# A change to a kernel

A Trainium2 kernel in raw Bass. Each change is traced through the code before it is run; then its result is given, and at the end why.

## The inputs

From the reference program:

~~~python
kernel_name = 'mk_flamingo_gated_d2_seqx_r8_9032a4'
~~~

The reference program's inputs, by name, type and shape:

~~~text
x: float32 [64, 64, 256]
ctx_2048: float32 [64, 64, 256]
g_xattn: float32 [2]
g_ffn: float32 [2]
L0_xattn_Wq: float32 [64, 64]
L0_xattn_bq: float32 [64]
L0_xattn_Wk: float32 [64, 64]
L0_xattn_bk: float32 [64]
L0_xattn_Wv: float32 [64, 64]
L0_xattn_bv: float32 [64]
L0_xattn_Wo: float32 [64, 64]
L0_xattn_bo: float32 [64]
L0_ffn_gate_w: float32 [256, 8]
L0_ffn_w_gate_up: float32 [8, 256, 1024]
L0_ffn_w_down: float32 [8, 512, 256]
L0_ffn_shared_gate_up: float32 [256, 1024]
L0_ffn_shared_down: float32 [512, 256]
L1_xattn_w_input: float32 [8, 32, 32]
L1_xattn_b_input: float32 [8, 32]
L1_xattn_w_a: float32 [8, 32, 32]
L1_xattn_b_a: float32 [8, 32]
L1_xattn_a_param: float32 [256]
L1_ffn_W1: float32 [1024, 256]
L1_ffn_W2: float32 [256, 1024]
L1_ffn_W3: float32 [1024, 256]
~~~

## The kernel

This version passes the check below. Parts that the changes do not touch are left out, as marked.

~~~python
import itertools
from contextlib import ExitStack
import numpy as np
import concourse.bass as bass
from concourse import mybir
F32 = mybir.dt.float32
F32R = mybir.dt.float32r
I32 = mybir.dt.int32
U32 = mybir.dt.uint32
ACT = mybir.ActivationFunctionType
ALU = mybir.AluOpType
AX_X = mybir.AxisListType.X
P = 128
BATCH, CH, D = 64, 64, 256
TILES = BATCH * CH // P
HEADS, DH = 8, 8
UNITS, UH = 4, 4
EXPERTS, FF = 8, 512
FF2 = 1024
GROUP = 512
GT = GROUP // P
GROUPS = BATCH * CH // GROUP
EPS = 1e-5
RING = 4
REGION = BATCH * CH + P
# ... lines 26 to 31 left out
ROUTE_AT = {name: (sum(size for _, size in ROUTE_SIZES[:n]), own) for n, (name, own) in enumerate(ROUTE_SIZES)}
# ... lines 33 to 43 left out
def wait_count(eng, sem, count):
    if not (isinstance(count, int) and count <= 0):
        eng.wait_ge(sem, count)
def wait_alone(eng):
    eng.nop(nofuse=True)
def attention(nc, dram, x, ident, tanh_gain):
# ... lines 50 to 52 left out
    MAX_ROWS = slice(3, P, 16)
    PEEL_FIRST, PEEL_LAST = (-3, -2, -1, 0, 1), tuple(range(26, 34))
    with ExitStack() as ctx:
        def sb(name, shape, dt=F32):
            return ctx.enter_context(nc.sbuf_tensor(name, shape, dt))
        def ps(name, shape, dt=F32):
            return ctx.enter_context(nc.psum_tensor(name, shape, dt))
        def sem(name):
            return nc.alloc_semaphore(name)
        w_in = sb("w_in", [P, 5, P])
        w_out = sb("w_out", [P, P])
        bias = sb("bias", [P, 6])
        rope = sb("rope", [P, 2, D])
# ... lines 66 to 68 left out
        ones_rows = sb("ones_rows", [2 * HEADS, 2, D], F32R)
# ... lines 70 to 82 left out
        turned_bias = {a: sb(f"{a}_turned_bias", [P, D]) for a in "qk"}
        bare = {a: sb(f"{a}_bare", [P, D]) for a in "qk"}
# ... lines 85 to 87 left out
        k_st = [sb(f"k_st{r}", [P, UNITS, D], F32R) for r in range(RING)]
# ... lines 89 to 98 left out
        s_ps = [ps(f"s_ps{r}", [P, 2, 2, D]) for r in range(2)]
        st_ps = ps("st_ps", [P, 2, 2, D])
# ... lines 101 to 107 stand in the diff
        m_stacked = [sem(f"m_stacked{r}") for r in range(RING)]
        names = ("values_cleared q_first_cleared q_cleared k_cleared ones_made zeros_made ones_set tanh_ready half_set bias_turned "
                 "value_bias_made bias_summed bias_ready w_high_made w_low_made "
# ... lines 111 to 116 left out
        s = {name: sem(name) for name in names}
        def steps(eng, body, before_loop=None, after_first=None):
            for n in PEEL_FIRST:
                body(n, n, 0)
                if n == -2 and after_first:
                    after_first()
            if before_loop:
                before_loop()
            with eng.Fori(0, (PEEL_LAST[0] - PEEL_FIRST[-1] - 1) // RING) as i:
                for c in range(PEEL_FIRST[-1] + 1, PEEL_FIRST[-1] + 1 + RING):
                    body(i * RING + c, c, i)
            for n in PEEL_LAST:
                body(n, n, 0)
        def there(n, c, k):
            return not isinstance(n, int) or 0 <= n + k < TILES
        def uses(c, i, k):
            return i + (c + k) // RING + 1
        def x_row(n):
            return x[:, n, :] if isinstance(n, int) else x[:, bass.ds(n, 1), :]
        def like_row(n, t):
            return t[:] if isinstance(n, int) else t[:].rearrange("p (o t) -> p o t", o=1)
        def later(p, lag):
            return (p - lag) // STEPS, (p - lag) % STEPS
        block = ctx.enter_context(nc.Block())
        @block.sync
# ... lines 142 to 163 stand in the diff
                    sp.dma_start(c_in[r][:], ctx_rows[bass.ds(n + 4, 1), :, :] if not isinstance(n, int)
                                 else ctx_rows[n + 4:n + 5, :, :]).then_inc(c_loaded[r], 16)
                if there(n, c, 2):
                    r = (c + 2) % RING
# ... lines 168 to 175 left out
                if there(n, c, 0):
                    r = c % RING
                    sp.wait_ge(s["m_taken"], n + 1)
                    sp.dma_start(q_st[r][MAX_ROWS, :, :].bitcast(F32), m_rows[:, :].bitcast(F32)).then_inc(m_stacked[r], 16)
                if there(n, c, 2):
                    r = (c + 2) % RING
# ... lines 182 to 184 left out
                            .then_inc(q_stacked[r], 16)
# ... lines 186 to 191 stand in the diff
                    sp.wait_ge(s["k_high"], n + 4)
                    wait_alone(sp)
                    for t in range(2):
                        sp.dma_start(k_st[r][t:P:4, :, :].bitcast(F32), part["k"][:, 0, :].bitcast(F32))\
# ... lines 196 to 201 left out
        def _(pool):
# ... lines 203 to 228 left out
            def parts_of(a, n, c, i, k):
# ... lines 230 to 235 left out
                if there(n, c, k - 1):
                    pool.wait_ge({"q": q_stacked, "k": k_stacked}[a][(c + k - 1) % RING],
# ... lines 238 to 241 left out
                nc.gpsimd.tensor_tensor(part[a][:, 1, :], whole[a][:], part[a][:, 0, :].bitcast(F32),
                                        ALU.subtract).then_inc(s[a + "_split"], 1)
            def clear_rest():
                for r in range(1, RING):
                    nc.gpsimd.memset(q_st[r][:].bitcast(F32), 0.0).then_inc(s["q_cleared"], 1)
            def body(n, c, i):
                if there(n, c, 3):
                    pool.wait_ge(c_loaded[(c + 3) % RING], 16 * uses(c, i, 3))
# ... lines 250 to 263 stand in the diff
                    nc.gpsimd.tensor_tensor(row, row, like_row(n, y_sb), ALU.add).then_inc(s["y_free"], 1)
            steps(pool, body)
        @block.vector
        def _(dve):
            def clear_values(rings):
                for r in rings:
                    nc.vector.memset(v_st[r][:], 0.0).then_inc(s["values_cleared"], 1)
# ... lines 271 to 300 stand in the diff
                nc.vector.tensor_tensor(roped[a][:].rearrange("p a t -> p (a t)"), misc[:],
                                        rope[:].rearrange("p a t -> p (a t)"), ALU.mult).then_inc(s[a + "_roped"], 1)
            def split_max(n, c):
                dve.wait_ge(s["max_taken"], (n + 1) * STEPS)
                wait_count(dve, s["m_turned"], n)
                rows = row_max[c % 2][:].rearrange("p (j v) -> p j v", j=UH)
                m = m_parts[:].rearrange("p (j l v) -> p j l v", j=UH, l=2)
                nc.vector.tensor_scalar(m[:, :, 0, :].bitcast(F32R), rows, -1.0, None, ALU.mult).then_inc(s["m_high"], 1)
                dve.wait_ge(s["m_high"], n + 1)
                nc.vector.scalar_tensor_tensor(out=m[:, :, 1, :].bitcast(F32R), in0=rows, scalar=-1.0,
                                               in1=m[:, :, 0, :], op0=ALU.mult, op1=ALU.subtract).then_inc(s["m_split"], 1)
# ... lines 312 to 318 left out
            def normalize_out(tile, b):
# ... lines 320 to 322 left out
                nc.vector.reciprocal(o_rcp[:].unsqueeze(2), o[:, :, DH:DH + 1]).then_inc(s["rcp_ready"], 1)
# ... lines 324 to 331 left out
            def body(n, c, i):
                for p in range(STEPS):
# ... lines 334 to 336 left out
                        take_max(n, c, p)
# ... lines 338 to 344 stand in the diff
                        normalize_out(n - 1, 0)
# ... lines 346 to 351 stand in the diff
                dve.wait_ge(s["tanh_ready"], 1)
# ... lines 353 to 359 stand in the diff
            nc.scalar.activation(tanh_gain[:], gains[:], ACT.Tanh).then_inc(s["tanh_ready"], 1)
            def body(n, c, i):
                for p in range(STEPS):
# ... lines 363 to 370 left out
                    if p == 1 and there(n, c, 0):
                        act.wait_ge(s["m_turned"], n + 1)
                        if there(n, c, -1):
                            act.wait_ge(m_stacked[(c - 1) % RING], 16 * uses(c, i, -1))
# ... lines 375 to 389 left out
                    if p == 7 and there(n, c, 2):
# ... lines 391 to 395 left out
                        nc.scalar.copy(v_st[r][:, :, :, 0:DH],
                                       misc[:, 0:2 * P].rearrange("p (a h d) -> p a h d", a=2, d=DH))\
                            .then_inc(s["v_stored"], 1)
# ... lines 399 to 405 stand in the diff
                for t in range(2):
                    for k, (w, part_of) in enumerate(((w_high, high), (w_low, high), (w_high, low))):
                        last = nc.tensor.matmul(misc[:, t * D:(t + 1) * D], w[:, at + t, :], part_of[a][:],
                                                start=(k == 0), stop=(k == 2))
                last.then_inc(s[a + "_projected"], 1)
            def scores(c, p):
                r = (c + 1) % RING
                for half_ in range(2):
                    for at in range(2):
                        u, j = (2 * p + at) // UH, (2 * p + at) % UH
                        rows = slice(32 * j, 32 * j + 32)
                        yield (s_ps[p % 2][:, at, half_, :], q_st[r][rows, u, half_ * P:(half_ + 1) * P],
                               k_st[r][rows, u, :])
            def scores_turned(c, k, t):
                r = (c + k) % RING
                for half_ in range(2):
                    for at in range(2):
                        u, j = (2 * t + at) // UH, (2 * t + at) % UH
                        rows = slice(32 * j, 32 * j + 32)
                        yield (st_ps[:, at, half_, :], k_st[r][rows, u, half_ * P:(half_ + 1) * P], q_st[r][rows, u, :])
            def score_step(n, c, i, p):
# ... lines 427 to 429 left out
                if turned:
                    if t == 0:
                        pe.wait_ge(m_stacked[(c + k) % RING], 16 * uses(c, i, k))
                    wait_count(pe, s["exp_done"], STEPS * (n + k) + t)
                    wait_alone(pe)
                if plain:
                    if p == 0:
# ... lines 437 to 443 stand in the diff
                        for out, w, moving in of[at:at + 2]:
                            last = nc.tensor.matmul(out, w, moving, start=True, stop=True)
                        if of and at == 2:
# ... lines 447 to 462 left out
            def turn_out(b):
                for half_, u in ((h, u) for h in range(2) for u in range(2)):
                    at = (2 * half_ + u) * P
# ... lines 466 to 468 left out
            def body(n, c, i):
# ... lines 470 to 544 left out
def experts(nc, dram, x, ident, tanh_gain, xs, ys, result_at, shares, attn, half_rotated, flow, w13):
    CHUNKS = FF // P
    PIECE = 2 * FF
    ROUTER = EXPERTS
    PIECES = 3 * (EXPERTS + 1)
    SLOT = 2 * 3 * PIECE
    XT_RING, XN_RING = 3, 4
# ... lines 552 to 554 left out
    with ExitStack() as ctx:
        def sb(name, shape, dt=F32):
            return ctx.enter_context(nc.sbuf_tensor(name + "_moe", shape, dt))
        def ps(name, shape, dt=F32):
            return ctx.enter_context(nc.psum_tensor(name + "_moe", shape, dt))
        def sem(name):
            return nc.alloc_semaphore(name + "_moe")
        consts = sb("consts", [P, ROUTE_CONSTS])
        def const(name):
            at, size = ROUTE_AT[name]
            return consts[:, at:at + size]
        up_to_mask = const("up_to").rearrange("p (a b) -> p a b", b=ROUTER)
        tri = sb("tri", [P, P])
        ones = sb("ones", [P, P])
        zeros = sb("zeros", [P, D])
        w_all = sb("w_all", [P, 3, 2, 3, PIECE], F32R)
# ... lines 571 to 578 stand in the diff
        rstd = sb("rstd", [P, GT])
        shift = sb("shift", [P, GT])
# ... lines 581 to 586 left out
        xt_hi, xt_lo = ([sb(name, [P, 2, GROUP], F32R), *late]
# ... lines 588 to 594 left out
        chosen = sb("chosen", [P, GT, ROUTER])
        chosen_logits = sb("chosen_logits", [P, GT, ROUTER])
        pair_sum = sb("pair_sum", [P, GT])
# ... lines 598 to 605 stand in the diff
        both_sum = sb("both_sum", [P, TILES])
        start = sb("start", [P, ROUTER])
# ... lines 608 to 612 left out
        slots = sb("slots", [P, 2, TILES], U32)
        counts = sb("counts", [P, ROUTER])
        over = sb("over", [P, ROUTER, TILES])
        tiles_of = sb("tiles_of", [P, ROUTER])
        up_to = sb("up_to", [P, ROUTER, ROUTER])
# ... lines 618 to 623 stand in the diff
        live = sb("live", [P, ROUTER])
        last_use = sb("last_use", [P, ROUTER])
# ... lines 626 to 628 left out
        ROW, NEED, WHERE = range(3)
# ... lines 630 to 634 left out
        batch_mask = sb("batch_mask", [P, 2])
# ... lines 636 to 642 left out
        t_ps = [ps(f"t_ps{r}", [P, GROUP]) for r in range(2)]
        rank_ps = t_ps[1][:, 0:GT * ROUTER].rearrange("p (t e) -> p t e", e=ROUTER)
        total_ps = t_ps[1][:, GT * ROUTER:(GT + 1) * ROUTER]
        consts_in, zeros_set, filled = sem("consts_in"), sem("zeros_set"), sem("filled")
        piece_in = [sem(f"piece_in{r}") for r in range(2)]
        piece_brought = [sem(f"piece_brought{r}") for r in range(2)]
        sent = [sem(f"sent{r}") for r in range(XN_RING)]
        rows_loaded = [sem(f"rows_loaded{r}") for r in range(4)]
        y_stored = [sem(f"y_stored{r}") for r in range(4)]
        context_in = [sem(f"context_in{r}") for r in range(2)]
        w2_in, w2_stored = sem("w2_in"), sem("w2_stored")
        w13_in = [sem(f"w13_in{r}") for r in range(2)]
        s = {name: sem(name) for name in
# ... lines 656 to 662 stand in the diff
        r2 = {name: sem("r_" + name) for name in
              "turned hi_taken lo_taken gate_done up_done silu_done product_done h_turned h_high h_low "
              "down_done y_taken butterflies w13_high w13_low".split()}
        pooling = {name: sem("pool_" + name) for name in
# ... lines 667 to 675 left out
        def there(n, k):
            return not isinstance(n, int) or 0 <= n + k < NT
        def uses(c, i, k):
            return i + (c + k) // 4 + 1
        def looked_up(eng, what, n, low, high):
            at = tab[0:1, what, n:n + 1] if isinstance(n, int) else tab[0:1, what, bass.ds(n, 1)]
            return eng.value_load(at, min_val=low, max_val=high)
        block = ctx.enter_context(nc.Block())
# ... lines 684 to 690 stand in the diff
                    sp.wait_ge(s["first_split"], 1)
                sp.dma_start(stage[p % 2][:], dram["experts"][0, p]).then_inc(piece_in[p % 2], 16)
            for p in range(3, 6):
                sp.wait_ge(s["w_split"], max(p - 1, 3))
                sp.dma_start(stage[p % 2][:], dram["experts"][p // 3, p % 3]).then_inc(piece_in[p % 2], 16)
            sp.wait_ge(zeros_set, 1)
            for b in range(8):
                at = EXPERTS * REGION + b * P
                sp.dma_start(xs[at:at + P, :], zeros[:]).then_inc(filled, 16)
            sp.wait_ge(s["fill_ready"], 1)
            for e in range(EXPERTS):
                at = sp.value_load(fill_tab[0:1, e:e + 1], min_val=e * REGION, max_val=e * REGION + REGION - P)
                sp.dma_start(xs[bass.ds(at, P), :], zeros[:]).then_inc(filled, 16)
# ... lines 704 to 707 left out
            def load(n, c):
                at = looked_up(sp, ROW, n, 0, EXPERTS * REGION + 7 * P)
# ... lines 710 to 715 left out
            def body(n, c, i):
# ... lines 717 to 724 left out
                if there(n, -1):
                    sp.wait_ge(r2["y_taken"], n)
                    rows = ys[(n - 1) * P:n * P, :] if isinstance(n, int) else ys[bass.ds((n - 1) * P, P), :]
# ... lines 728 to 732 left out
        def _(pool):
# ... lines 734 to 777 left out
            def rotate():
# ... lines 779 to 783 left out
                for n, span in enumerate((1, 2, 4)):
                    src = w2[n % 2].rearrange("p (a two b) d -> p a two (b d)", two=2, b=span)
                    dst = w2[1 - n % 2].rearrange("p (a two b) d -> p a two (b d)", two=2, b=span)
# ... lines 787 to 826 left out
        def _(act):
            def high_of(j):
                for kc in range(2):
                    act.wait_ge(s["turned"], 2 * j + kc + 1)
                    if j >= XT_RING:
                        act.wait_ge(s["up_done"], CHUNKS * (j - XT_RING + 1))
                    nc.scalar.copy(xt_hi[j % XT_RING][:, kc, :], t_ps[kc][:]).then_inc(s["hi_taken"], 1)
            def norm_of(j):
# ... lines 835 to 837 left out
                for t in range(GT):
                    last = nc.scalar.activation(xn[j % XN_RING][:, t, :], x[:, GT * j + t, :], ACT.Identity,
                                                bias=shift[:, t:t + 1], scale=rstd[:, t:t + 1])
                last.then_inc(s["xn_ready"], 1)
# ... lines 842 to 847 stand in the diff
            first_high(0)
            norm_of(0)
# ... lines 850 to 857 stand in the diff
                    n = CHUNKS * g + m
                    act.wait_ge(s["product_done"], n + 1)
                    wait_count(act, s["down_done"], n + 1 - CHUNKS)
                    nc.scalar.copy(h_hi[:, m, :], h_all[m % 2][:]).then_inc(s["hi_done"], 1)
                for m in range(CHUNKS):
# ... lines 863 to 868 left out
                    if m == 1 and g + 2 < GROUPS:
                        norm_of(g + 2)
                    if m == 2 and g + 1 < GROUPS:
                        lead_of(g + 1)
# ... lines 873 to 878 stand in the diff
                    wait_count(act, r2["up_done"], n)
                    nc.scalar.copy(t_hi[(c + 1) % 2], t_ps[0][:, 0:D]).then_inc(r2["hi_taken"], 1)
                if there(n, -1):
                    act.wait_ge(r2["h_turned"], n)
                    act.wait_ge(r2["down_done"], n)
                    nc.scalar.copy(ht_hi, t_ps[1][:]).then_inc(r2["h_high"], 1)
# ... lines 885 to 888 left out
                if there(n, -1):
                    act.wait_ge(r2["down_done"], n + 1)
                    if there(n, -5):
                        act.wait_ge(y_stored[(c - 1) % 4], 16 * uses(c, i, -5))
# ... lines 893 to 898 left out
        def _(dve):
            def stats_of(j):
                for t in range(GT):
                    last = nc.vector.bn_stats(stats[:, t, :], x[:, GT * j + t, :])
                last.then_inc(s["stats_raw"], 1)
                dve.wait_ge(s["stats_raw"], j + 1)
                wait_count(dve, s["eps_added"], j)
                wait_alone(dve)
                for t in range(GT):
                    last = nc.vector.bn_aggr(mean_var[:, t, :], stats[:, t, :])
                last.then_inc(s["stats_done"], 1)
# ... lines 910 to 933 left out
            def choose(j):
# ... lines 935 to 938 left out
                nc.vector.tensor_tensor(level[:], two.to_broadcast(wide), one.to_broadcast(wide), ALU.is_ge)\
                    .then_inc(s["levels_made"], 1)
                dve.wait_ge(s["levels_made"], j + 1)
                nc.vector.tensor_tensor(level[:], level[:], above[:], ALU.subtract).then_inc(s["levels_less"], 1)
                dve.wait_ge(s["levels_less"], j + 1)
                nc.vector.tensor_tensor(level[:].rearrange("p t a b -> p t (a b)"),
                                        level[:].rearrange("p t a b -> p t (a b)"),
                                        const("earlier").unsqueeze(1).to_broadcast([P, GT, ROUTER * ROUTER]), ALU.mult)\
                    .then_inc(s["levels_masked"], 1)
                dve.wait_ge(s["levels_masked"], j + 1)
                nc.vector.tensor_tensor(above[:], above[:], level[:], ALU.add).then_inc(s["above_added"], 1)
                dve.wait_ge(s["above_added"], j + 1)
                nc.vector.tensor_reduce(place[:], above[:], AX_X, ALU.add).then_inc(s["placed"], 1)
# ... lines 952 to 969 stand in the diff
                dve.wait_ge(s["ranked"], j + 1)
                row_of = row_all[:, at, :]
                nc.vector.tensor_tensor(row_of, rank_ps, chosen[:], ALU.mult).then_inc(s["rows_made"], 1)
                dve.wait_ge(s["rows_made"], j + 1)
                nc.vector.tensor_reduce(pair[:, 0, :], row_of, AX_X, ALU.max)
                nc.vector.tensor_reduce(row_sum[:], row_of, AX_X, ALU.add).then_inc(s["rows_summed"], 1)
# ... lines 976 to 981 left out
                nc.vector.tensor_scalar(slots[:, :, at], pair[:], -1.0, None, ALU.add).then_inc(s["slots_ready"], 1)
# ... lines 983 to 997 left out
            def add(g):
                dve.wait_ge(s["down_done"], CHUNKS * (g + 1))
                rows = x[:, GT * g:GT * g + GT, :]
# ... lines 1001 to 1078 left out
            def weigh():
                dve.wait_ge(pooling["exp_done"], 1)
                nc.vector.tensor_reduce(total[:], weight_t[:], AX_X, ALU.add).then_inc(pooling["totalled"], 1)
# ... lines 1082 to 1086 left out
            def spread():
                dve.wait_ge(pooling["turned_back"], 1)
                wide = [P, 2 * TILES, 2, RH // 2]
                nc.vector.tensor_tensor(attn[:].rearrange("p n a (b h) -> p (n a) b h", b=2),
                                        t_ps[0][:, 0:TILES * RH].rearrange("p (q h) -> p q h", h=RH // 2).unsqueeze(2)
# ... lines 1092 to 1103 stand in the diff
            first_low(0)
            low_of(0)
# ... lines 1106 to 1111 left out
            dve.wait_ge(s["taken_set"], 1)
# ... lines 1113 to 1151 left out
            def body(n, c, i):
# ... lines 1153 to 1182 left out
        def _(pe):
            def turn(j):
                pe.wait_ge(s["xn_ready"], j + 1)
                wait_count(pe, s["lo_taken"], 2 * j)
                wait_count(pe, s["logits_ready"], j)
                wait_count(pe, s["rows_made"], j - 1)
                for kc in range(2):
                    for t in range(GT):
# ... lines 1191 to 1219 stand in the diff
                for bank, base, before, done in ((g_ps, 0, "silu_done", "gate_done"),
                                                 (u_ps, FF, "product_done", "up_done")):
                    wait_count(pe, s[before], n - 1)
                    at = base + m * P
                    for t, (kc, w, b) in enumerate((kc, w, b) for kc in range(2) for w, b in ((0, 0), (1, 0), (0, 1))):
# ... lines 1225 to 1227 left out
            def down(g, m):
# ... lines 1229 to 1231 left out
                for t in range(GT):
                    for a, (h, w) in enumerate(((h_hi, 0), (h_hi, 1), (h_lo, 0))):
# ... lines 1234 to 1236 left out
                                                stop=(m == CHUNKS - 1 and a == 2), skip_group_check=True)
# ... lines 1238 to 1252 stand in the diff
                        down(g - 1, m + 2)
                    if m == 2 and g + 2 < GROUPS:
# ... lines 1255 to 1257 left out
                    if m == 3 and g + 1 < GROUPS:
                        rank(g + 1)
# ... lines 1260 to 1266 stand in the diff
            pe.wait_ge(s["product_done"], CHUNKS * GROUPS)
            def body(n, c, i):
# ... lines 1269 to 1271 left out
                if there(n, 1):
                    pe.wait_ge(rows_loaded[(c + 1) % 4], 16 * uses(c, i, 1))
                    wait_count(pe, r2["lo_taken"], n + 1)
# ... lines 1275 to 1327 left out
def gate_and_ffn(nc, dram, x, ident, tanh_gain, ys, result_at, shares, attn, half_rotated, w13, out):
# ... lines 1329 to 1332 left out
    with ExitStack() as ctx:
        def sb(name, shape, dt=F32):
            return ctx.enter_context(nc.sbuf_tensor(name + "_tail", shape, dt))
        def ps(name, shape, dt=F32):
            return ctx.enter_context(nc.psum_tensor(name + "_tail", shape, dt))
        def sem(name):
            return nc.alloc_semaphore(name + "_tail")
# ... lines 1340 to 1345 left out
        ones = sb("ones", [P, 1])
# ... lines 1347 to 1350 left out
        bias = sb("bias", [P, 2, 2])
# ... lines 1352 to 1369 left out
        xt_hi = [sb(f"xt_hi{r}", [P, 2, GROUP], F32R) for r in range(2)]
        xt_lo = [sb(f"xt_lo{r}", [P, 2, GROUP], F32R) for r in range(2)]
# ... lines 1372 to 1381 left out
        t_ps = ps("t_ps", [P, 2, GROUP])
# ... lines 1383 to 1412 left out
        def _(sp):
# ... lines 1414 to 1417 left out
            rows = dram["ctx_2048"][0:BATCH, :, :].rearrange("(n b) c t -> (b c) n t", b=2)
# ... lines 1419 to 1579 left out
            def stats_of(k, j):
                if k == "gate":
                    dve.wait_ge(s["combined"], 2 * GT * (j + 1))
                else:
                    dve.wait_ge(s["updated"], j + 1)
                for t in range(GT):
                    last = nc.vector.bn_stats(stats[k][:, t, :], x[:, GT * j + t, :])
                last.then_inc(norm[k]["stats_raw"], 1)
                dve.wait_ge(norm[k]["stats_raw"], j + 1)
                wait_count(dve, norm[k]["eps_added"], j)
                wait_alone(dve)
                for t in range(GT):
                    last = nc.vector.bn_aggr(mean_var[k][:, t, :], stats[k][:, t, :])
                last.then_inc(norm[k]["stats_done"], 1)
# ... lines 1594 to 1735 left out
        def _(pe):
# ... lines 1737 to 1768 left out
            def products(st, m):
                n = number["ffn", st, m]
                wait_bank(pe, n)
                xt = xt_hi[st % 2], xt_lo[st % 2]
                for bank, base, done in ((g_ps, 0, "first_done"), (u_ps, FF2, "second_done")):
                    at = base + m * P
# ... lines 1775 to 1839 left out
def program(nc, dram, out):
    with ExitStack() as ctx:
# ... lines 1842 to 1849 left out
        ys = nc.dram_tensor("sorted_results", (TILES_MAX * P, D), F32, kind="Internal").ap()
# ... lines 1851 to 1853 left out
            def sb(name, shape):
                return early.enter_context(nc.sbuf_tensor(name + "_moe", shape, F32R))
            flow = ([sb(f"xt_hi{r}", [P, 2, GROUP]) for r in (1, 2)], [sb(f"xt_lo{r}", [P, 2, GROUP]) for r in (1, 2)],
                    sb("h_hi", [P, FF // P, GROUP]), sb("h_lo", [P, FF // P, GROUP]))
        w13 = [ctx.enter_context(nc.sbuf_tensor(f"w13_{part}", [P, 2, 2 * FF2], F32R)) for part in ("hi", "lo")]
# ... lines 1859 to 1861 left out
def layouts(a):
# ... lines 1863 to 1898 left out
    for gate, w in enumerate((a["L1_xattn_w_input"], a["L1_xattn_w_a"])):
        for h in range(8):
            at = h % 4 * 32
# ... lines 1902 to 1907 left out
    out["router"] = a["L0_ffn_gate_w"].reshape(2, P, EXPERTS).transpose(1, 0, 2)
    one_each = np.ones((EXPERTS, EXPERTS), np.float32)
    e = np.arange(EXPERTS)
    route = {"earlier": np.tril(one_each, -1).ravel(), "up_to": np.tril(one_each).ravel(),
             "taken": e * (REGION // P) + 1 / P, "first_row": e * REGION + 1, "whole_tiles": np.arange(TILES) * P,
# ... lines 1913 to 1918 stand in the diff
    import concourse.bacc as bacc
# ... lines 1920 to 1922 left out
    dram = {name: nc.dram_tensor(f"in_{name}", v.shape, mybir.dt.from_np(v.dtype), kind="ExternalInput").ap()
# ... lines 1924 to 1928 left out
~~~

## The check

Each version is built for the chip and then run in the instruction-level simulator with its race detector on. The run must end, and the outputs must be finite and agree with the reference within bounds. A version can fail by a data race, a semaphore race, a deadlock, NaN or inf, wrong values, a read of memory that it has not written, or a refusal by the build. The simulator fills memory that was never written with NaN and refuses most reads of bytes that still belong to an earlier tile. The race detector takes semaphore waits and drains, with what follows from them, as order. Queue order serves between TensorE's matmuls and transposes, except in the row-tile case below; on another engine it does not order a compute instruction's write after an earlier compute instruction's read, whatever the distance. It also counts as data races, when nothing orders them, two engines on one PSUM bank and 32-partition quadrant, reads included; two matmuls from different row tiles of one tiling mode into one bank and quadrant; and two Pool instructions in which different Q7 cores both read or both write the same 16 partitions, the cores being counted from each operand's start partition. A wait on an engine's compute instruction covers its earlier compute instructions. Most reads of SBUF or PSUM bytes last written under another tensor's name are refused, padding included.

## Change 1, to the kernel above

~~~diff
--- before.py
+++ after.py
@@ -101,7 +101,8 @@
         o_ps = ps("o_ps", [P, 2, D])
         misc = ps("misc", [P, 512])
         consts_in, more_consts_in = sem("consts_in"), sem("more_consts_in")
-        x_first_in, x_rest_in, ones_in = sem("x_first_in"), sem("x_rest_in"), sem("ones_in")
+        ones_in = [sem(f"ones_in{r}") for r in range(RING)]
+        x_loaded = [sem(f"x_loaded{r}") for r in range(RING)]
         c_loaded = [sem(f"c_loaded{r}") for r in range(RING)]
         q_stacked = [sem(f"q_stacked{r}") for r in range(RING)]
         k_stacked = [sem(f"k_stacked{r}") for r in range(RING)]
@@ -142,22 +143,24 @@
         def _(sp):
             rows = dram["x"].rearrange("(n b) c t -> (b c) n t", b=2)
             ctx_rows = dram["ctx_2048"].rearrange("(n b) c t -> n (b c) t", b=2)
+            def set_ones(r):
+                sp.wait_ge(s["k_cleared"], r + 1)
+                sp.dma_start(k_st[r][MAX_ROWS, :, :].bitcast(F32), ones_rows[:, :, :].bitcast(F32)).then_inc(ones_in[r], 16)
             sp.dma_start(c_in[0][:], ctx_rows[0:1, :, :]).then_inc(c_loaded[0], 16)
+            for dst, src in ((w_in[:], dram["w_in"]), (rope[:], dram["rope"]), (bias[:], dram["bias"])):
+                sp.dma_start(dst, src).then_inc(consts_in, 16)
+            sp.dma_start(x[:, 0, :], rows[:, 0, :]).then_inc(x_loaded[0], 16)
             sp.dma_start(c_in[1][:], ctx_rows[1:2, :, :]).then_inc(c_loaded[1], 16)
-            for dst, src in ((w_in[:], dram["w_in"]), (bias[:], dram["bias"]), (rope[:], dram["rope"])):
-                sp.dma_start(dst, src).then_inc(consts_in, 16)
-            sp.dma_start(x[:, 0:4, :], rows[:, 0:4, :]).then_inc(x_first_in, 16)
+            sp.dma_start(x[:, 1, :], rows[:, 1, :]).then_inc(x_loaded[1], 16)
             for dst, src in ((gains[:], dram["gains"]), (ident[:], dram["ident"]), (w_out[:], dram["w_out"])):
                 sp.dma_start(dst, src).then_inc(more_consts_in, 16)
             sp.wait_ge(s["ones_made"], 1)
             sp.wait_ge(s["zeros_made"], 1)
-            for r in range(RING):
-                sp.wait_ge(s["k_cleared"], r + 1)
-                sp.dma_start(k_st[r][MAX_ROWS, :, :].bitcast(F32), ones_rows[:, :, :].bitcast(F32)).then_inc(ones_in, 16)
+            set_ones(0)
             def body(n, c, i):
-                if isinstance(n, int) and n == -2:
-                    for t in range(4, TILES, 14):
-                        sp.dma_start(x[:, t:t + 14, :], rows[:, t:t + 14, :]).then_inc(x_rest_in, 16)
+                if there(n, c, 5):
+                    sp.dma_start(x_row(n + 5), rows[:, n + 5, :] if isinstance(n, int) else rows[:, bass.ds(n + 5, 1), :])\
+                        .then_inc(x_loaded[(c + 5) % RING], 16)
                 if there(n, c, 4) and not (isinstance(n, int) and n == -3):
                     r = c % RING
                     wait_count(sp, s["v_projected"], n + 1)
@@ -186,6 +189,9 @@
                     sp.wait_ge(s["q_split"], n + 3)
                     sp.dma_start(q_st[r][1:P:4, :, :].bitcast(F32), part["q"][:, 1, :].bitcast(F32))\
                         .then_inc(q_stacked[r], 16)
+                if isinstance(n, int) and n == -2:
+                    for r in range(1, RING):
+                        set_ones(r)
                 if there(n, c, 3):
                     r = (c + 3) % RING
                     wait_count(sp, s["st_scored"], STEPS * n)
@@ -250,14 +256,14 @@
                     split_input("k", n + 3, c_in[(c + 3) % RING])
                 if there(n, c, 2):
                     parts_of("q", n, c, i, 2)
+                if isinstance(n, int) and n == -2:
+                    clear_rest()
                 if there(n, c, 3):
                     normalize(n, 3)
                 if isinstance(n, int) and n == -3:
                     pool.wait_ge(s["bias_summed"], 2)
                 if there(n, c, 3):
                     parts_of("k", n, c, i, 3)
-                if isinstance(n, int) and n == -3:
-                    clear_rest()
                 if there(n, c, -2):
                     pool.wait_ge(s["y_taken"], n - 1)
                     row = x_row(n - 2)
@@ -271,30 +277,32 @@
                 dve.wait_ge(s["values_cleared"], rings[-1] + 1)
                 for r in rings:
                     nc.vector.memset(v_st[r][:, :, :, DH:DH + 1], 1.0).then_inc(s["ones_set"], 1)
-            def stats_of(n, k):
+            def stats_of(n, c, i, k):
                 wait_count(dve, s["stats_done"], n + k)
+                dve.wait_ge(x_loaded[(c + k) % RING], 16 * uses(c, i, k))
                 nc.vector.bn_stats(stats[:], x_row(n + k)).then_inc(s["stats_raw"], 1)
                 dve.wait_ge(s["stats_raw"], n + k + 1)
                 wait_count(dve, s["xn_ready"], n + k)
                 wait_alone(dve)
                 nc.vector.bn_aggr(mean_var[:], stats[:]).then_inc(s["stats_done"], 1)
+            def clear_keys(rings):
+                for r in rings:
+                    nc.vector.memset(k_st[r][:].bitcast(F32), 0.0).then_inc(s["k_cleared"], 1)
+            nc.vector.memset(ones_rows[:].bitcast(F32), 1.0).then_inc(s["ones_made"], 1)
+            clear_keys((0,))
             nc.vector.memset(q_st[0][:].bitcast(F32), 0.0).then_inc(s["q_first_cleared"], 1)
-            nc.vector.memset(ones_rows[:].bitcast(F32), 1.0).then_inc(s["ones_made"], 1)
-            for r in range(RING):
-                nc.vector.memset(k_st[r][:].bitcast(F32), 0.0).then_inc(s["k_cleared"], 1)
             dve.wait_ge(consts_in, 3 * 16)
             nc.vector.tensor_copy(w_high[:], w_in[:, 0:4, :]).then_inc(s["w_high_made"], 1)
             dve.wait_ge(s["w_high_made"], 1)
             nc.vector.tensor_tensor(w_low[:], w_in[:, 0:4, :], w_high[:].bitcast(F32), ALU.subtract)\
                 .then_inc(s["w_low_made"], 1)
-            for n, (a, at) in enumerate((("k", 2), ("q", 0))):
-                nc.vector.tensor_scalar(bare[a][:], rope[:, 0, :], bias[:, at:at + 1], None, ALU.mult)\
-                    .then_inc(s["bias_turned"], 1)
-                dve.wait_ge(s["bias_turned"], n + 1)
-                nc.vector.scalar_tensor_tensor(out=turned_bias[a][:], in0=rope[:, 1, :], scalar=bias[:, at + 1:at + 2],
-                                               in1=bare[a][:], op0=ALU.mult, op1=ALU.add).then_inc(s["bias_summed"], 1)
-            dve.wait_ge(s["bias_summed"], 2)
-            dve.wait_ge(x_first_in, 16)
+            def turn_bias():
+                for n, (a, at) in enumerate((("k", 2), ("q", 0))):
+                    nc.vector.tensor_scalar(bare[a][:], rope[:, 0, :], bias[:, at:at + 1], None, ALU.mult)\
+                        .then_inc(s["bias_turned"], 1)
+                    dve.wait_ge(s["bias_turned"], n + 1)
+                    nc.vector.scalar_tensor_tensor(out=turned_bias[a][:], in0=rope[:, 1, :], scalar=bias[:, at + 1:at + 2],
+                                                   in1=bare[a][:], op0=ALU.mult, op1=ALU.add).then_inc(s["bias_summed"], 1)
             def rope_parts(a, tile):
                 dve.wait_ge(s[a + "_projected"], tile + 1)
                 wait_count(dve, s[a + "_summed"], tile)
@@ -338,7 +346,9 @@
                     if p == 0 and there(n, c, -2):
                         normalize_out(n - 2, 1)
                     if p == 2 and there(n, c, 3):
-                        stats_of(n, 3)
+                        stats_of(n, c, i, 3)
+                    if p == 3 and isinstance(n, int) and n == -3:
+                        turn_bias()
                     if p == 2 and there(n, c, 2):
                         rope_parts("q", n + 2)
                     if p == 4 and there(n, c, -1):
@@ -346,6 +356,7 @@
                     if p == 5 and there(n, c, 3):
                         rope_parts("k", n + 3)
                     if p == 7 and isinstance(n, int) and n == -3:
+                        clear_keys(range(1, RING))
                         clear_values((0,))
             def prepare_rest():
                 clear_values((1, 2, 3))
@@ -353,7 +364,7 @@
                 dve.wait_ge(s["value_bias_made"], 1)
                 nc.vector.scalar_tensor_tensor(out=out_bias[:], in0=misc[:, 0:1], scalar=bias[:, 4:5],
                                                in1=tanh_gain[:, 0:1], op0=ALU.add, op1=ALU.mult).then_inc(s["bias_ready"], 1)
-            steps(dve, body, lambda: dve.wait_ge(x_rest_in, 32), prepare_rest)
+            steps(dve, body, None, prepare_rest)
         @block.scalar
         def _(act):
             act.wait_ge(more_consts_in, 3 * 16)
@@ -399,7 +410,6 @@
             steps(act, body, None, lambda: act.wait_ge(s["bias_ready"], 1))
         @block.tensor
         def _(pe):
-            pe.wait_ge(consts_in, 3 * 16)
             pe.wait_ge(s["w_low_made"], 1)
             def project(a, tile, at):
                 pe.wait_ge(s[a + "_input_low"], tile + 1)
@@ -437,7 +447,10 @@
                         pe.wait_ge(q_stacked[(c + 1) % RING], 64 * uses(c, i, 1))
                         pe.wait_ge(k_stacked[(c + 1) % RING], 48 * uses(c, i, 1))
                         if isinstance(n, int) and n == -1:
-                            pe.wait_ge(ones_in, 16 * RING)
+                            pe.wait_ge(ones_in[0], 16)
+                        if isinstance(n, int) and n == 0:
+                            for r in range(1, RING):
+                                pe.wait_ge(ones_in[r], 16)
                     wait_count(pe, s["max_taken"], (n + 1) * STEPS + p - 1)
                 for at in range(0, 4, 2):
                     for of, done in ((turned, "st_scored"), (plain, "scored")):
@@ -571,8 +584,9 @@
         w_flat = w_all[:].rearrange("p r s c n -> p (r s c n)")
         stage = [sb(f"stage{r}", [P, PIECE]) for r in range(2)]
         router_w = sb("router_w", [P, 2, ROUTER])
-        router_hi = sb("router_hi", [P, 2, ROUTER], F32R)
-        router_lo = sb("router_lo", [P, 2, ROUTER], F32R)
+        router_both = sb("router_both", [P, 2, 2, ROUTER], F32R)
+        router_high = sb("router_high", [P, 2, 2, ROUTER], F32R)
+        fold = sb("fold", [2 * ROUTER, ROUTER])
         stats = sb("stats", [P, GT, 6])
         mean_var = sb("mean_var", [P, GT, 2])
         var_eps = sb("var_eps", [P, GT])
@@ -598,8 +612,7 @@
         lead = sb("lead", [P, GT, ROUTER])
         tanh_lead = sb("tanh_lead", [P, GT, ROUTER])
         share = sb("share", [P, GT, ROUTER])
-        taken_here = sb("taken_here", [P, ROUTER])
-        taken = [sb(f"taken{r}", [P, ROUTER]) for r in range(2)]
+        taken = [sb(f"taken{r}", [P, GT + 1, ROUTER]) for r in range(2)]
         row_all = sb("row_all", [P, TILES, ROUTER])
         moved = sb("moved", [P, TILES, ROUTER])
         both = sb("both", [P, 2, TILES])
@@ -618,6 +631,7 @@
         end = sb("end", [P, ROUTER])
         past = sb("past", [P, NT_PAD, ROUTER])
         past_by = sb("past_by", [P, NT_PAD, ROUTER])
+        wide_logits = past[0:2 * ROUTER, 0:GROUP // ROUTER, :].rearrange("p n e -> p (n e)")
         before = sb("before", [P, NT_PAD])
         expert = sb("expert", [P, NT_PAD])
         tab = sb("tab", [P, 3, NT_PAD], I32)
@@ -656,7 +670,7 @@
              "half_set ones_set taken_set router_high router_split stats_raw stats_done eps_added rstd_ready shifted "
              "xn_ready turned hi_taken lo_taken first_high first_split w_high w_split "
              "gate_done up_done silu_done product_done hi_done lo_done down_done added "
-             "logits_made logits_ready levels_made levels_less levels_masked above_added placed chosen_set chosen_made "
+             "router_cleared router_copied logits_wide wide_taken logits_made logits_ready levels_made levels_less levels_masked above_added placed chosen_set chosen_made "
              "sum_made lead_ready tanh_made here_summed taken_ready ranked rows_made rows_summed pair_split slots_ready "
              "first_marked share_made share_summed shares_picked shares_split shares_ready "
              "counted table_step fill_ready rows_found weights_found rows_moved".split()}
@@ -684,7 +698,7 @@
         @block.sync
         def _(sp):
             for dst, src in ((router_w[:], dram["router"]), (consts[:], dram["route_consts"]), (tri[:], dram["tri"]),
-                             (batch_mask[:], dram["batch_mask"])):
+                             (batch_mask[:], dram["batch_mask"]), (fold[:], dram["fold"])):
                 sp.dma_start(dst, src).then_inc(consts_in, 16)
             for p in range(3):
                 if p == 2:
@@ -842,6 +856,10 @@
             def lead_of(j):
                 act.wait_ge(s["lead_ready"], j + 1)
                 nc.scalar.activation(tanh_lead[:], lead[:], ACT.Tanh).then_inc(s["tanh_made"], 1)
+            def take_wide(j):
+                act.wait_ge(s["logits_wide"], j + 1)
+                wait_count(act, s["logits_made"], j)
+                nc.scalar.copy(wide_logits[:], t_ps[0][0:2 * ROUTER, :]).then_inc(s["wide_taken"], 1)
             def first_high(p):
                 act.wait_ge(piece_in[p % 2], 16 * (p // 2 + 1))
                 nc.scalar.copy(w_all[:, 0, 0, p, :], stage[p % 2][:]).then_inc(s["first_high"], 1)
@@ -850,8 +868,10 @@
             high_of(0)
             first_high(1)
             norm_of(1)
+            take_wide(0)
             first_high(2)
             high_of(1)
+            take_wide(1)
             lead_of(0)
             for g in range(GROUPS):
                 def high(m):
@@ -873,6 +893,8 @@
                     if m == 2 and g + 2 < GROUPS:
                         high_of(g + 2)
                 high(CHUNKS - 1)
+                if g + 2 < GROUPS:
+                    take_wide(g + 2)
             def body(n, c, i):
                 if there(n, 1):
                     act.wait_ge(r2["turned"], n + 2)
@@ -952,18 +974,26 @@
                 dve.wait_ge(s["placed"], j + 1)
                 nc.vector.tensor_scalar(chosen[:], place[:], 2.0, None, ALU.is_lt).then_inc(s["chosen_set"], 1)
                 dve.wait_ge(s["chosen_set"], j + 1)
-                nc.vector.tensor_reduce(taken_here[:], chosen[:].rearrange("p t e -> p e t"), AX_X, ALU.add)\
+                wait_count(dve, s["ranked"], j - 1)
+                here = taken[j % 2]
+                nc.vector.tensor_tensor(here[:, 1, :], here[:, 0, :], chosen[:, 0, :], ALU.add)\
                     .then_inc(s["here_summed"], 1)
                 nc.vector.tensor_tensor(chosen_logits[:], chosen[:], logits[:], ALU.mult).then_inc(s["chosen_made"], 1)
-                dve.wait_ge(s["here_summed"], j + 1)
-                nc.vector.tensor_tensor(taken[(j + 1) % 2][:], taken[j % 2][:], taken_here[:], ALU.add)\
-                    .then_inc(s["taken_ready"], 1)
+                dve.wait_ge(s["here_summed"], 3 * j + 1)
+                nc.vector.tensor_tensor(here[:, 2, :], here[:, 1, :], chosen[:, 1, :], ALU.add)\
+                    .then_inc(s["here_summed"], 1)
                 dve.wait_ge(s["chosen_made"], j + 1)
                 nc.vector.tensor_reduce(pair_sum[:], chosen_logits[:], AX_X, ALU.add).then_inc(s["sum_made"], 1)
+                dve.wait_ge(s["here_summed"], 3 * j + 2)
+                nc.vector.tensor_tensor(here[:, 3, :], here[:, 2, :], chosen[:, 2, :], ALU.add)\
+                    .then_inc(s["here_summed"], 1)
                 dve.wait_ge(s["sum_made"], j + 1)
                 nc.vector.scalar_tensor_tensor(out=lead[:], in0=pair_sum[:].unsqueeze(2).to_broadcast([P, GT, ROUTER]),
                                                scalar=-0.5, in1=logits[:], op0=ALU.mult, op1=ALU.add)\
                     .then_inc(s["lead_ready"], 1)
+                dve.wait_ge(s["here_summed"], 3 * j + 3)
+                nc.vector.tensor_tensor(taken[(j + 1) % 2][:, 0, :], here[:, 3, :], chosen[:, 3, :], ALU.add)\
+                    .then_inc(s["taken_ready"], 1)
                 dve.wait_ge(s["taken_ready"], j + 1)
             def slots_of(j):
                 at = slice(GT * j, GT * j + GT)
@@ -1092,12 +1122,16 @@
                                         .to_broadcast(wide),
                                         batch_mask[:].unsqueeze(1).unsqueeze(3).to_broadcast(wide), ALU.mult)\
                     .then_inc(pooling["spread"], 1)
-            dve.wait_ge(consts_in, 4 * 16)
-            nc.vector.tensor_copy(taken[0][:], const("taken")).then_inc(s["taken_set"], 1)
-            nc.vector.tensor_copy(router_hi[:], router_w[:]).then_inc(s["router_high"], 1)
+            nc.vector.memset(router_high[:].bitcast(F32), 0.0).then_inc(s["router_cleared"], 1)
+            dve.wait_ge(consts_in, 5 * 16)
+            nc.vector.tensor_copy(taken[0][:, 0, :], const("taken")).then_inc(s["taken_set"], 1)
+            nc.vector.tensor_copy(router_both[:, :, 0, :], router_w[:]).then_inc(s["router_high"], 1)
+            dve.wait_ge(s["router_cleared"], 1)
+            nc.vector.tensor_copy(router_high[:, :, 0, :], router_w[:]).then_inc(s["router_copied"], 1)
             stats_of(0)
             dve.wait_ge(s["router_high"], 1)
-            nc.vector.tensor_tensor(router_lo[:], router_w[:], router_hi[:].bitcast(F32), ALU.subtract)\
+            nc.vector.tensor_tensor(router_both[:, :, 1, :], router_w[:], router_both[:, :, 0, :].bitcast(F32),
+                                    ALU.subtract)\
                 .then_inc(s["router_split"], 1)
             shift_of(0)
             stats_of(1)
@@ -1191,29 +1225,27 @@
                         last = nc.tensor.transpose(t_ps[kc][:, t * P:(t + 1) * P],
                                                    xn[j % XN_RING][:, t, kc * P:(kc + 1) * P], ident[:])
                     last.then_inc(s["turned"], 1)
-            def terms(hi, lo):
-                return (hi, router_hi), (hi, router_lo), (lo, router_hi)
+            def make_wide(j):
+                pe.wait_ge(s["lo_taken"], 2 * j + 2)
+                for n, (w, xt) in enumerate(((router_both, xt_hi[j % XT_RING]), (router_high, xt_lo[j % XT_RING]))):
+                    for kc in range(2):
+                        last = nc.tensor.matmul(t_ps[0][0:2 * ROUTER, :], w[:, kc, :, :].rearrange("p a e -> p (a e)"),
+                                                xt[:, kc, :], start=(n == 0 and kc == 0), stop=(n == 1 and kc == 1))
+                last.then_inc(s["logits_wide"], 1)
             def make_logits(j):
-                pe.wait_ge(s["lo_taken"], 2 * j + 2)
+                pe.wait_ge(s["wide_taken"], j + 1)
                 for t in range(GT):
-                    for kc in range(2):
-                        for a, (xt, w) in enumerate(terms(xt_hi[j % XT_RING], xt_lo[j % XT_RING])):
-                            last = nc.tensor.matmul(t_ps[0][:, t * ROUTER:(t + 1) * ROUTER],
-                                                    xt[:, kc, t * P:(t + 1) * P], w[:, kc, :],
-                                                    start=(kc == 0 and a == 0), stop=(kc == 1 and a == 2))
+                    last = nc.tensor.matmul(t_ps[0][:, t * ROUTER:(t + 1) * ROUTER], wide_logits[:, t * P:(t + 1) * P],
+                                            fold[:], start=True, stop=True)
                 last.then_inc(s["logits_made"], 1)
             def rank(j):
                 pe.wait_ge(s["taken_ready"], j + 1)
                 pe.wait_ge(s["lo_taken"], min(2 * j + 4, 2 * GROUPS))
                 if j == GROUPS - 1:
-                    nc.tensor.matmul(total_ps, ones[:], taken[(j + 1) % 2][:], start=True, stop=True)\
+                    nc.tensor.matmul(total_ps, ones[:], taken[(j + 1) % 2][:, 0, :], start=True, stop=True)\
                         .then_inc(s["counted"], 1)
                 nc.tensor.matmul(rank_ps, tri[:], chosen[:], start=True, stop=False)
-                for t in range(GT - 1):
-                    nc.tensor.matmul(rank_ps[:, t + 1:GT, :], ones[:],
-                                     chosen[:, t:t + 1, :].to_broadcast([P, GT - 1 - t, ROUTER]), start=False, stop=False)
-                nc.tensor.matmul(rank_ps, ones[:], taken[j % 2][:].unsqueeze(1).to_broadcast([P, GT, ROUTER]),
-                                 start=False, stop=True).then_inc(s["ranked"], 1)
+                nc.tensor.matmul(rank_ps, ones[:], taken[j % 2][:, 0:GT, :], start=False, stop=True).then_inc(s["ranked"], 1)
             def products(g, m):
                 n = CHUNKS * g + m
                 xt = xt_hi[g % XT_RING], xt_lo[g % XT_RING]
@@ -1238,15 +1270,18 @@
                 last.then_inc(s["down_done"], 1)
             turn(0)
             pe.wait_ge(s["router_split"], 1)
+            make_wide(0)
             make_logits(0)
             turn(1)
-            make_logits(1)
+            make_wide(1)
             pe.wait_ge(s["ones_set"], 1)
             for g in range(GROUPS):
                 if g == 0:
                     pe.wait_ge(s["first_split"], 2)
                 for m in range(CHUNKS):
                     products(g, m)
+                    if m == 0 and g + 1 < GROUPS:
+                        make_logits(g + 1)
                     if m == 0 and g == 0:
                         rank(0)
                     if m < 2 and g > 0:
@@ -1260,7 +1295,7 @@
                     if m >= 2:
                         down(g, m - 2)
                 if g + 2 < GROUPS:
-                    make_logits(g + 2)
+                    make_wide(g + 2)
             for m in (2, 3):
                 down(GROUPS - 1, m)
             pe.wait_ge(s["weights_found"], 1)
@@ -1913,6 +1948,7 @@
              "tile": np.arange(NT_PAD), "first": e == 0, "turn": e + 1, "expert": e}
     out["route_consts"] = np.broadcast_to(np.concatenate([route[name] for name, _ in ROUTE_SIZES]).astype(np.float32),
                                           (P, ROUTE_CONSTS))
+    out["fold"] = np.tile(np.eye(EXPERTS, dtype=np.float32), (2, 1))
     out["tri"] = np.triu(np.ones((P, P), np.float32), 1)
     return {name: np.ascontiguousarray(v) for name, v in out.items()}
 def kernel(**inputs):
~~~

### Trace

1. Hunks in order.
- Attention semaphores: `x_first_in`, `x_rest_in` and `ones_in` become rings `ones_in[0..3]` and `x_loaded[0..3]`.
- SP: tiles 0 and 1 of x are loaded first, tile n+5 in each body. `set_ones(0)` runs early, rings 1..3 in body -2.
- Pool: `clear_rest` (`q_st[1..3]`) moves from the end of n=-3 to the middle of n=-2.
- DVE: `x_loaded` wait in `stats_of`; `clear_keys` split; `turn_bias` moved to n=-3, p=3; final x wait gone.
- PE: direct `consts_in` wait removed; `ones_in` waits per ring.
- Experts buffers: `router_both`, `router_high`, `fold`, five-slot `taken`, and `wide_logits` as a view of `past`; four new semaphores; a fifth constants DMA.
- ACT: `take_wide`. DVE: running sums in `choose`. PE: `make_wide`, short `make_logits`, two-matmul `rank`, new call places. Layout: `fold`.

2. x coverage. Preloads give tiles 0 and 1. Body n=-3 loads 2, n=-2 loads 3, n=-1 loads 4. The Fori covers n=2..25 (24/4 = 6 trips), loading 7..30; n=26 loads 31, and `there` is false from 27. All 32 rows are loaded once. Shapes are [P,D] for an int and [P,1,D] for a register on both sides.

3. x counts. Tile 0 (c=-3, k=3) waits 16*(0//4+1)=16 on ring 0. With c=2, i=0 it is tile 5, ring 1, 16*2=32. With c=5, i=5 it is tile 28, ring 0, 16*(5+2+1)=128, its eighth load. The counts agree.

4. Can tile m+4's DMA share `x_loaded` with tile m still in flight? Tile m+4 is issued in body m-1. Body m-2 of SP held `sp.wait_ge(s["q_split"], n + 3)`, the split for tile m, which comes from normalised x through `stats_done` and DVE's `x_loaded` wait. For tile 4 at n=-1, body -2 waited for `q_split` 1. The two are never both pending, so the partial-increment hazard the Trainium skill describes on its DMA page does not arise.

5. Keys. `clear_keys((0,))` gives `k_cleared` 1, and `set_ones(0)` waits for it, so SP's k DMA into `k_st[0]` in body -3 is behind the clear. Rings 1..3 are cleared at DVE n=-3, p=7. In SP body -2 `set_ones(1..3)` wait for 2, 3, 4 and precede the k DMA with r=(-2+3)%4=1. The ones go to partitions 3, 19, ..., which are 3 mod 4; the printed stack rows `t:P:4` have t 0 and 1. The low part's row is left out.

6. Does PE read ones before they land? Plain scores at n=-1 use `k_st[0]` after `ones_in[0]`; n=0 uses ring 1 after waits on 1..3. Turned scores need `m_stacked` first, hence earlier plain scores of the same ring. Order holds.

7. Could body -2 lock? DVE reaches p=7 after `rope_parts("k", 0)`, which needs PE and Pool on tile 0. Pool's `parts_of` there has no stacked wait, since n+k-1 is -1. SP is not needed for it.

8. Moved `clear_rest`. SP stacks q tile 1 into `q_st[1]` in body -1, behind `q_high` 2 and `q_split` 2, issued by Pool after the clears. For tile 0 the target is `q_st[0]`, cleared by DVE. Whichever hidden line waits for `q_cleared`, Pool reaches the clears with no SP dependency beyond loads already issued. This closes on the q order printed.

9. Moved bias. Pool's `wait_ge(s["bias_summed"], 2)` stands before the first `parts_of("k")`; the first q part is one body later. `turn_bias` at p=3 precedes `rope_parts("k")` at p=5. DVE holds `consts_in` 48. PE's removed wait follows through `w_low_made`, a DVE instruction after that wait.

10. Router operands. `router_both[:, kc]` is [P,16], xt [P,512], output [16,512] F32, exactly one 2 KiB bank. Rows 0..7 gather hi·hi plus hi·lo(x); rows 8..15 gather lo·hi plus zero, from the memset half of `router_high`. `fold` is two stacked identities [16,8], so a column sum restores the three terms. Memset, copies and `router_both` precede `router_split` in DVE, and PE waits for that. `fold` lands before DVE's `consts_in` 80, so PE has it too. Another waiter at 64 in the hidden lines cannot be excluded.

11. `wide_logits`: 64*8=512 columns of `past`, needing NT_PAD at least 64. Two choices per token make 64 tiles before padding per expert, so NT_PAD must exceed that. ACT writes and PE reads under the same tensor name. ACT's `wait_count(act, s["logits_made"], j)` protects the previous PE reads. The later table use of `past` comes after all logits have been consumed.

12. Bank `t_ps[0]`. `turn(j)` waits `logits_ready` j; `make_wide(j)` waits `lo_taken` 2j+2; ACT copies after `logits_wide` j+1; `make_logits(j)` waits `wide_taken` j+1. Trips: prologue wide 0, logits 0, turn 1, wide 1; g=0: products(0,0), logits 1, turn 2, wide 2; g=5: logits 6, turn 7, wide 7; g=6: logits 7; g=7: none. Between wide and logits only products and `t_ps[1]` work occur. K=16 from partition 0 keeps one row tile in `make_logits`.

13. xt ring 3: `high_of(j)` waits `up_done` of group j-3, whose make_wide is earlier in PE order. No stale overwrite.

14. New cycle? ACT's `take_wide(1)` precedes `lead_of(0)` and needs DVE's `low_of(1)`. A loop would need DVE to wait for `tanh_made` before `low_of(1)`; that order is left out. `rank(0)` already waits `lo_taken` 4, so `slots_of(0)` follows `low_of(1)`, and the share work that reads tanh plausibly does too. `make_logits(1)` now sits behind products(0,0), which wants `first_split` 2; `choose(1)` overwrites `chosen`, read by `rank(0)` after those products, so it was already behind them. At group ends `take_wide(g+2)` needs `low_of(g+2)`, which PE required at the same place before.

15. Running sums. `here[t]` = base plus chosen[0..t-1]; ones times it gives the base, the cross-tile counts and the constant. tri adds the in-tile prefix. This equals the old sum. `here_summed` waits 3j+1, 3j+2, 3j+3 match three increments per call. Slot 0 of `taken[(j+1)%2]` is overwritten in `choose(j)` while `rank(j-1)` may read it: does the j-1 wait suffice? `slots_of(j-1)` waits `ranked` j and must read the single `chosen` before `choose(j)` rewrites it, which covers it. `taken_set` is waited for before the loop.

16. Capacity: about 0.4 KiB more SBUF per partition and nine more semaphores. The Trainium skill gives 256 semaphores per core, of which some are reserved; the total cannot be formed from the printed lines.

17. Weighing: no printed line yields a fault. The riskiest new access is ACT's write of `wide_logits` against PE's reads, closed by the `logits_made` wait. The remaining doubts include a hidden ACT/DVE order and the semaphore total. The forecast is a pass.

Verdict before the run: it passes the check (chance of passing: 77 in 100).

### Result

The version passed the check. It also gave the right result on a Trainium2 chip.

## Why change 1 passed

A near version failed with a semaphore race:

~~~text
SemaphoreRace: PE (I-2328) waits for semaphore $102 ones_in >= 16, which can be met by SP (I-65) (incremented it to 16) and also by SP (I-88) (incremented it to 64): on hardware the wait may pass after either.
~~~

From that version to this one:

~~~diff
--- before.py
+++ after.py
@@ -102,5 +102,5 @@
         misc = ps("misc", [P, 512])
         consts_in, more_consts_in = sem("consts_in"), sem("more_consts_in")
-        ones_in = sem("ones_in")
+        ones_in = [sem(f"ones_in{r}") for r in range(RING)]
         x_loaded = [sem(f"x_loaded{r}") for r in range(RING)]
         c_loaded = [sem(f"c_loaded{r}") for r in range(RING)]
@@ -146,5 +146,5 @@
             def set_ones(r):
                 sp.wait_ge(s["k_cleared"], r + 1)
-                sp.dma_start(k_st[r][MAX_ROWS, :, :].bitcast(F32), ones_rows[:, :, :].bitcast(F32)).then_inc(ones_in, 16)
+                sp.dma_start(k_st[r][MAX_ROWS, :, :].bitcast(F32), ones_rows[:, :, :].bitcast(F32)).then_inc(ones_in[r], 16)
             sp.dma_start(c_in[0][:], ctx_rows[0:1, :, :]).then_inc(c_loaded[0], 16)
             for dst, src in ((w_in[:], dram["w_in"]), (rope[:], dram["rope"]), (bias[:], dram["bias"])):
@@ -448,7 +448,8 @@
                         pe.wait_ge(k_stacked[(c + 1) % RING], 48 * uses(c, i, 1))
                         if isinstance(n, int) and n == -1:
-                            pe.wait_ge(ones_in, 16)
+                            pe.wait_ge(ones_in[0], 16)
                         if isinstance(n, int) and n == 0:
-                            pe.wait_ge(ones_in, 16 * RING)
+                            for r in range(1, RING):
+                                pe.wait_ge(ones_in[r], 16)
                     wait_count(pe, s["max_taken"], (n + 1) * STEPS + p - 1)
                 for at in range(0, 4, 2):
~~~

The delicate place is PE's first plain scores, which use `k_st[0]` at n=-1 while ones for the other rings may already be on their way. SP issues `set_ones(0)` before its loop and `set_ones(1)` to `set_ones(3)` in body -2, and PE's wait holds none of them back.

In the near version all four DMAs raised one `ones_in`, and PE waited for 16. The message names that PE wait and two SP increments, to 16 and to 64. These are likely the first and the last of the four DMAs. The count could not tell PE which increment met its wait.

Here `.then_inc(ones_in[r], 16)` gives each ring its own count. `pe.wait_ge(ones_in[0], 16)` can be met only by the fill of `k_st[0]`, and at n=0 the loop over `range(1, RING)` waits for the other three. Each semaphore gets one DMA and one target, 16.

The deciding rule, that an increment which the wait did not count but by which it can also be met must be ordered after the wait or after the increments it counted, lies behind the message. The Trainium skill's DMA page gives the chip's side: two DMAs in flight on one semaphore can fill the count before the earlier one has landed. The near version's behaviour on a chip was not run.

The trace in hindsight. Step 6 decided it, naming `ones_in[0]` and the waits on 1..3, but it only asked about landing. It never asked whether another increment could meet the wait; step 4 asked that for `x_loaded` only. Step 12 has a loose phrase, harmless to its conclusion, "only products and t_ps[1] work occur": between `make_wide` and the matching `make_logits` PE issues at most products, since `rank` follows the logits. Steps 5, 8, 10, 13, 14 and 15 leaned on left-out lines; 14 guessed with "plausibly". The passing result settles the hidden `consts_in` waiter, the ACT/DVE order and the semaphore total for this version.

To carry over. When a change spreads several DMAs that raise one semaphore over time and waits for part of their total, check whether a later DMA can be issued when neither that wait has passed nor the DMAs it counts have landed; here one semaphore per ring slot keeps each wait tied to its own DMA.
